# A change to a kernel

A Trainium2 kernel in raw Bass. Each change is traced through the code before it is run; then its result is given, and at the end why.

## The inputs

From the reference program:

~~~python
kernel_name = 'mk_seq_preln_d1_jaxref_r8_d4a0fb'
~~~

The reference program's inputs, by name, type and shape:

~~~text
L0_attn_x: float32 [2, 1024, 128]
L0_attn_Wq: float32 [512, 128]
L0_attn_Wk: float32 [512, 128]
L0_attn_Wv: float32 [1024, 128]
L0_attn_Wg: float32 [1024, 128]
L0_attn_Wo: float32 [128, 1024]
L0_attn_gn_weight: float32 [1024]
L0_attn_gn_bias: float32 [1024]
L0_ffn_centroids: float32 [8, 128]
L0_ffn_ln_g: float32 [8, 128]
L0_ffn_ln_b: float32 [8, 128]
L0_ffn_W1: float32 [8, 128, 512]
L0_ffn_b1: float32 [8, 512]
L0_ffn_W2: float32 [8, 512, 128]
L0_ffn_b2: float32 [8, 128]
~~~

## The kernel

This version passes the check below. Parts that the changes do not touch are left out, as marked.

~~~python
from contextlib import ExitStack
import numpy as np
import concourse.bass as bass
from concourse import mybir
F32 = mybir.dt.float32
F32R = mybir.dt.float32r
I32 = mybir.dt.int32
U32 = mybir.dt.uint32
ALU = mybir.AluOpType
ACT = mybir.ActivationFunctionType
AX = mybir.AxisListType
ds = bass.ds
P = 128
B, T, HID = 2, 1024, 128
H, D, V = 8, 64, 128
NC = T // P
HP = H // 2
E, F = 8, 512
FC = F // P
EPS = 1e-5
NTOK = B * T
NT = NTOK // P
SLOTS = NT + E - 1
SLOTW = 24
QT = NT
RING = 4
LEAD = RING + 1
LAG = LEAD + 1
PAD_ROW = 4096
_at = 0
def _col(n):
    global _at
    _at += n
    return slice(_at - n, _at)
C_ID = _col(P)
C_COS = _col(NC * D)
C_SIN = _col(NC * D)
C_GV = _col(H)
C_EPS = _col(H)
C_GCV = _col(HP * V)
C_MASK = _col(H * P)
C_PART = _col(1)
C_TRI = _col(P)
C_IOTA = _col(P)
C_SLOT = _col(SLOTW)
C_FIRST = _col(E)
C_STEP = _col(NT)
C_TOK = _col(NT)
C_ONES = _col(P)
C_ALL = _at
def constants():
    c = np.zeros((P, C_ALL), np.float32)
    i = np.arange(P)
    c[:, C_ID] = np.eye(P)
    inv = (np.float32(1.0) / np.float32(10000.0) ** (np.arange(0, D, 2, dtype=np.float32) / np.float32(D))).astype(np.float32)
    ang = np.arange(T, dtype=np.float32)[:, None] * inv[None, :]
    cos = np.concatenate([np.cos(ang), np.cos(ang)], 1)
    sin = np.concatenate([-np.sin(ang), np.sin(ang)], 1)
    c[:, C_COS] = cos.reshape(NC, P, D).transpose(1, 0, 2).reshape(P, -1)
    c[:, C_SIN] = sin.reshape(NC, P, D).transpose(1, 0, 2).reshape(P, -1)
    gamma = 1.0 - 2.0 ** (-5.0 - np.arange(H, dtype=np.float64))
    c[:, C_GV] = gamma[None, :] ** (P - i)[:, None]
    c[:, C_EPS] = D * EPS * gamma[None, :] ** (-2.0 * i)[:, None]
    for half in range(2):
        c[half * D:(half + 1) * D, C_GCV] = np.repeat(gamma[half::2] ** P, V)
    causal = (i[None, :] >= i[:, None]).astype(np.float64)
    order = [2 * p + half for half in range(2) for p in range(HP)]
    c[:, C_MASK] = (causal[:, None, :] * gamma[order][None, :, None] ** -i[:, None, None].astype(np.float64)).reshape(P, -1)
    c[:, C_TRI] = i[:, None] < i[None, :]
    c[:, C_IOTA] = i
    c[:, C_PART] = i[:, None]
    c[:, C_SLOT] = np.arange(SLOTW)
    c[:, C_FIRST] = E - np.arange(E)
    c[:, C_STEP] = P * np.arange(NT)
    tok = (np.arange(B)[None, None, :] * T + np.arange(NC)[None, :, None] * P + i[:, None, None]) + 1
    c[:, C_TOK] = tok.reshape(P, NT)
    c[:, C_ONES] = 1.0
    return c
def preln_retention_moe_kernel(nc, x_in, wqkvg_in, wo_in, gn_in, cen_in, lng_in, lnb_in,
                               w1_in, b1_in, w2_in, b2_in, const_in, out):
    ctx = ExitStack()
    with ctx:
        def sb(name, shape, dt=F32):
            return ctx.enter_context(nc.sbuf_tensor(name, shape, dt))
        def sem(name):
            return ctx.enter_context(nc.semaphore(name))
        payload = nc.dram_tensor("payload", (NTOK, 2 * HID), F32, kind="Internal").ap()
        cst = sb("cst", [P, C_ALL])
        x_all = sb("x_all", [P, B, NC, HID])
        w_raw = sb("w_raw", [P, 3072])
        w_hi = sb("w_hi", [P, 3072], F32R)
        w_lo = sb("w_lo", [P, 3072], F32R)
        wo = sb("wo", [P, H, HID])
        gn = sb("gn", [P, 2, H])
        cen = sb("cen", [P, E])
        lng = sb("lng", [P, E])
        lnb = sb("lnb", [P, E])
        w1 = sb("w1", [P, E * F])
        w2 = sb("w2", [P, E, FC, HID])
        b2_rep = sb("b2_rep", [P, E * HID])
        b1 = sb("b1", [P, E * FC])
        xn = sb("xn", [P, B, HID])
        xT_hi = sb("xT_hi", [P, B, P], F32R)
        xT_lo = sb("xT_lo", [P, B, P], F32R)
        rot = sb("rot", [P, 4, 512])
# ... lines 106 to 131 left out
        bankA, bankB, bankC, bankD = [ctx.enter_context(nc.psum_tensor(f"bank{c}", [P, 512], F32)) for c in "ABCD"]
        ring = [bankA, bankD, bankB, bankC]
        bankU = [[ctx.enter_context(nc.psum_tensor(f"bankU{b}{par}", [P, 512], F32)) for par in range(2)] for b in range(B)]
        route = sb("route", [P, 128])
        best, first, rank, tile_f, row_f = [route[:, 2 * k:2 * k + 2] for k in range(5)]
        eq, chosen, before, placed = [route[:, 16 + 16 * k:32 + 16 * k].rearrange("p (b e) -> p b e", b=B) for k in range(4)]
# ... lines 138 to 144 left out
        over = plan[:, 0:128].rearrange("p (e j) -> p e j", e=E)
        below = plan[:, 128:320].rearrange("p (k e) -> p k e", e=E)
        below2 = plan[:, 320:512].rearrange("p (k e) -> p k e", e=E)
        passed, col, empty = [plan[:, 512 + SLOTW * k:536 + SLOTW * k] for k in range(3)]
# ... lines 149 to 158 left out
        hidT = sgf[:, 2560:3584].rearrange("p (a c t) -> p a c t", a=2, c=FC)
        w1_cur = sb("w1_cur", [P, 2, F])
        w2_cur = sb("w2_cur", [P, RING, F])
        b1_cur = sb("b1_cur", [P, RING, FC])
# ... lines 163 to 172 left out
        w1_in_sem = sem("w1_in_sem")
        w2_in_sem = sem("w2_in_sem")
        b_in = [sem("b1_in_sem"), sem("b2_in_sem")]
# ... lines 176 to 195 left out
        plan_done, table_done = sem("plan_done"), sem("table_done")
# ... lines 197 to 200 left out
        ezT_mm, exT_done, w1_done, w2_done, h_mm, hid_done = (
            sem(n) for n in ("ezT_mm", "exT_done", "w1_done", "w2_done", "h_mm", "hid_done"))
        y_mm, eo_done, resid_done = (sem(n) for n in ("y_mm", "eo_done", "resid_done"))
        block = ctx.enter_context(nc.Block())
        @block.sync
        def _(sp):
            x_rows = x_in.rearrange("b (n p) d -> p b n d", p=P)
            for b in range(B):
                sp.dma_start(x_all[:, b, 0:2, :], x_rows[:, b, 0:2, :]).then_inc(x_in_sem[0], 16)
            sp.dma_start(cst[:, C_ID], const_in[:, C_ID]).then_inc(id_in, 16)
            for i in range(3):
                sp.dma_start(w_raw[:, 1024 * i:1024 * i + 1024], wqkvg_in[:, 1024 * i:1024 * i + 1024]).then_inc(w_in[i], 16)
            sp.dma_start(cst[:, P:C_GCV.start], const_in[:, P:C_GCV.start]).then_inc(c_in[0], 16)
            for b in range(B):
                sp.dma_start(x_all[:, b, 2:NC, :], x_rows[:, b, 2:NC, :]).then_inc(x_in_sem[1], 16)
            sp.dma_start(cst[:, C_GCV.start:C_ALL], const_in[:, C_GCV.start:C_ALL]).then_inc(c_in[1], 16)
            sp.dma_start(gn[:, :, :], gn_in).then_inc(small_in, 16)
            sp.dma_start(cen[:, :], cen_in).then_inc(small_in, 16)
            sp.dma_start(lng[:, :], lng_in).then_inc(small_in, 16)
            sp.dma_start(lnb[:, :], lnb_in).then_inc(small_in, 16)
            sp.dma_start(wo[:, :, :], wo_in).then_inc(wo_in_sem, 16)
            sp.dma_start(w1[:, :], w1_in).then_inc(w1_in_sem, 16)
            sp.dma_start(w2[:, :, :, :], w2_in).then_inc(w2_in_sem, 16)
            sp.dma_start(b1[:, :], b1_in).then_inc(b_in[0], 16)
            sp.dma_start(b2_rep[:, :], b2_in.partition_broadcast(P)).then_inc(b_in[1], 16)
            def store_rows(n):
                sp.wait_ge(rn_done, n)
                sp.wait_ge(rs_done, n)
                sp.dma_start(payload.rearrange("(b n p) c -> p b n c", b=B, p=P)[:, :, ds(n - 1, 1), :]
                             .rearrange("p b a c -> p b (a c)"), rows[:, :, :]).then_inc(pay_out, 16)
            with sp.Fori(1, NC + 1) as n:
                store_rows(n)
        @block.gpsimd
        def _(pool):
            chain = {"base": 0, "n": 0}
            def link(ins):
                chain["n"] += 1
                ins.then_inc(pool_chain, 1)
                pool.wait_ge(pool_chain, chain["base"] + chain["n"])
            pool.memset(half_row[:, :], -0.5).then_inc(pool_init, 1)
# ... lines 241 to 243 left out
            def rstd(out_ap, in_ap):
                return pool.tensor_tensor(out_ap, in_ap, half_row[:, 0:in_ap.shape[1]], ALU.pow)
            def rstd_heads(n, b):
                pool.wait_ge(u_var, 2 * n + b + 1)
                link(rstd(rs_u[:, b, :], ve_u[:, b, :]))
                pool.tensor_tensor(nb_u[:, b, :], mean_u[:, b, :], rs_u[:, b, :], ALU.mult).then_inc(u_rstd, 1)
            def decay_state(n, b):
                pool.wait_ge(u_mm, 2 * n + b + 1)
                pool.tensor_tensor(state[:, b, :], state[:, b, :], cst[:, C_GCV], ALU.mult).then_inc(decayed, 1)
            def rotate(n, i):
                pool.wait_ge(rot_mul, 4 * n + i + 1)
                pool.tensor_tensor(rot[:, i, :], rot[:, i, :], rot_sin[:, i % 2, :], ALU.add).then_inc(rot_add, 1)
            def gate(n, j):
                pool.wait_ge(za_done, 4 * n + j + 1)
                y = yT[:, 2 * j:2 * j + 2, :].rearrange("p h n -> p (h n)")
                pool.tensor_tensor(y, y, sg[:, ds(n % 2, 1), 2 * j:2 * j + 2, :].rearrange("p a h n -> p (a h n)"),
                                   ALU.mult).then_inc(y_done, 1)
            def weigh_keys(n, b):
                pool.wait_ge(rot_add, 4 * n + 2 * b + 2)
                pool.tensor_tensor(kg[:, b, :].rearrange("p (h d) -> p h d", h=H),
                                   rot[:, 2 * b + 1, :].rearrange("p (h d) -> p h d", h=H),
                                   cst[:, C_GV].unsqueeze(2).broadcast_to([P, H, D]), ALU.mult).then_inc(kg_done, 1)
            def step(n, prev2, prev, cur, next1, next2):
                if prev:
                    gate(n - 1, 0)
                    if cur:
                        gate(n - 1, 1)
                if next1:
                    for i in range(4):
                        rotate(n + 1, i)
                if prev:
                    gate(n - 1, 2)
                    if cur:
                        gate(n - 1, 3)
                if cur:
                    rstd_heads(n, 0)
                    if prev and next1:
                        decay_state(n, 0)
                        decay_state(n, 1)
                    rstd_heads(n, 1)
                if prev:
                    pool.wait_ge(z_var, n)
                    rstd(rs_z, tmp_z[2]).then_inc(z_rstd, 1)
                    pool.wait_ge(z_rstd, 2 * n - 1)
                    link(pool.tensor_tensor(pool_z, rs_z, rs_z, ALU.mult))
                    link(pool.tensor_tensor(pool_z, pool_z, var_z, ALU.mult))
                    link(pool.tensor_tensor(pool_z, pool_z, eps_x[:, 0:B], ALU.add))
                    rstd(rs2_z, pool_z).then_inc(z_rstd, 1)
                    if prev2:
                        pool.wait_ge(pay_out, 16 * n - 16)
                    pool.wait_ge(z2_done, n)
                    pool.tensor_tensor(rows[:, :, 0:HID], x2[:, :, :], z2[:, :, :], ALU.add).then_inc(rs_done, 1)
                if next2:
                    for b in range(B):
                        pool.wait_ge(st_mm, 2 * n + b + 1)
                        weigh_keys(n + 1, b)
            def rstd_x(i, c):
                pool.wait_ge(x_var, i + 1)
                link(rstd(rs_x[:, c], ve_x[:, c]))
                pool.tensor_tensor(nb_x[:, c], mean_x[:, c], rs_x[:, c], ALU.mult).then_inc(x_nb, 1)
            rstd_x(0, slice(0, 2 * B))
            for i in range(4):
# ... lines 306 to 322 left out
            def place(t, slot):
                pool.tensor_tensor(at[:, slot, :], table[:, ds(t, 1), :].rearrange("p a w -> p (a w)"), zero_u[:, :],
                                   ALU.add).then_inc(row_placed, 1)
            def gather(j, slot):
                pool.indirect_dma_start(out=erow[:, j, :], out_offset=None, in_=payload,
                                        in_offset=bass.IndirectOffsetOnAxis(ap=at[:, slot, 1:2], axis=0),
                                        bounds_check=last_token, oob_is_err=False).then_inc(e_in[j], 16)
            def scatter(j):
                pool.indirect_dma_start(out=out.rearrange("b t d -> (b t) d"), in_=eout[:, j, :], in_offset=None,
                                        out_offset=bass.IndirectOffsetOnAxis(ap=at[:, (j + 1) % RING, 0:1], axis=0),
                                        bounds_check=last_token, oob_is_err=False).then_inc(e_out[j], 16)
            def tile(k, j, turn, has_prev2, has_gather):
                if has_gather:
                    pool.wait_ge(resid_done, k + 1)
                    pool.wait_ge(ezT_mm, k + 2)
                if has_prev2:
                    pool.wait_ge(eo_done, k - 1)
                if not (isinstance(turn, int) and turn == 0):
                    if j > 0:
                        pool.wait_ge(e_out[j - 1], 16 * turn)
                    if j == RING - 1:
                        pool.wait_ge(e_out[j], 16 * turn)
                pool.wait_ge(row_placed, k + LEAD)
                place(k + LEAD, j)
                if has_gather:
                    gather(j, (j - 1) % RING)
                if has_prev2:
                    scatter((j - 2) % RING)
# ... lines 351 to 364 left out
            for k in range(SLOTS - 7, SLOTS):
                tile(k, k % RING, k // RING, True, k + 4 < SLOTS)
            pool.wait_ge(eo_done, SLOTS - 1)
            pool.wait_ge(e_out[(SLOTS - 5) % RING], 16 * len(range((SLOTS - 5) % RING, SLOTS - 4, RING)))
            pool.wait_ge(row_placed, SLOTS + LEAD)
            place(SLOTS + LEAD, SLOTS % RING)
            scatter((SLOTS - 2) % RING)
            pool.wait_ge(eo_done, SLOTS)
            pool.wait_ge(row_placed, SLOTS + LEAD + 1)
            scatter((SLOTS - 1) % RING)
            for j in range(RING):
                pool.wait_ge(e_out[j], 16 * len(range(j, SLOTS, RING)))
        @block.scalar
        def _(act):
            def normalise_x(n):
                if isinstance(n, int) and n == 0:
                    act.wait_ge(x_nb, 1)
                else:
                    act.wait_ge(xT_mm, n)
                for b in range(B):
                    a = act.activation(xn[:, b, :], x_all[:, b, ds(n, 1), :].rearrange("p a d -> p (a d)"), ACT.Identity,
                                       scale=rs_x[:, ds(n * B + b, 1)], bias=nb_x[:, ds(n * B + b, 1)])
                a.then_inc(xn_done, 1)
            def x_high(n):
                act.wait_ge(xT_mm, n + 1)
                act.activation(xT_hi[:, :, :].rearrange("p b t -> p (b t)"), bankU[0][1][:, 0:B * P], ACT.Copy).then_inc(xT_hi_done, 1)
            def normalise_heads(n, b):
                act.wait_ge(u_rstd, 2 * n + b + 1)
                for h in range(H):
                    a = act.activation(z[:, b, h * V:(h + 1) * V], bankU[b][h % 2][:, (h // 2) * V:(h // 2 + 1) * V], ACT.Identity,
                                       scale=rs_u[:, b, h:h + 1], bias=nb_u[:, b, h:h + 1])
                a.then_inc(z_done, 1)
            def open_gate(n, prev2):
                for j in range(4):
                    act.wait_ge(g_mm, 4 * n + j + 1)
                    if prev2:
                        act.wait_ge(y_done, 4 * n - 7 + j)
                    act.activation(sg[:, ds(n % 2, 1), 2 * j:2 * j + 2, :].rearrange("p a h n -> p (a h n)"),
                                   ring[j][:, :], ACT.Silu).then_inc(sg_done, 1)
            def weigh_heads(n, j):
                act.wait_ge(zT_mm, 4 * n + 1 + j)
                for h in (2 * j, 2 * j + 1):
                    a = act.activation(yT[:, h, :], bankU[j // 2][j % 2][:, (h % 2) * 256:(h % 2) * 256 + 256], ACT.Identity,
                                       scale=gn[:, 0, h:h + 1], bias=gn[:, 1, h:h + 1])
                a.then_inc(za_done, 1)
            def copy_z2(n, bank):
                act.wait_ge(z2T_mm, n + 1)
                act.activation(z2T[:, :, :].rearrange("p b t -> p (b t)"), bank[:, 0:B * P], ACT.Copy).then_inc(z2T_done, 1)
            def copy_logits(n, bank):
                act.wait_ge(lg_mm, n + 1)
                act.activation(logit[:, :, :].rearrange("p b e -> p (b e)"), bank[:, 256:256 + B * E], ACT.Copy).then_inc(lg_done, 1)
            def copy_v(n):
                for i in range(4):
                    act.wait_ge(v_mm, 4 * n + i + 1)
                    act.activation(v_sb[:, i // 2, 512 * (i % 2):512 * (i % 2) + 512], ring[i][:, :], ACT.Copy).then_inc(v_done, 1)
            def copy_qk(n):
                for i in range(4):
                    act.wait_ge(qkT_mm, 4 * n + i + 1)
                    act.activation(qkT[:, i, :], ring[i][:, :], ACT.Copy).then_inc(qkT_done, 1)
            def step(n, prev2, prev, cur, next1, next2):
                if prev:
                    for j in range(4):
                        weigh_heads(n - 1, j)
                        if j == 1 and not cur:
                            copy_logits(n - 2, bankB)
                if next1:
                    open_gate(n + 1, prev)
                if next2:
                    normalise_x(n + 2)
                if cur:
                    normalise_heads(n, 0)
                if next1:
                    copy_v(n + 1)
                if prev and next1:
                    copy_z2(n - 1, bankU[0][0])
                if next2:
                    x_high(n + 2)
                if next1:
                    copy_qk(n + 1)
                if prev and next1:
                    copy_logits(n - 1, bankU[0][0])
                if cur:
                    normalise_heads(n, 1)
                if not next1:
                    copy_z2(n - 1, bankB)
                if not cur:
                    copy_logits(n - 1, bankB)
            for i in range(3):
                act.wait_ge(w_in[i], 16)
                act.activation(w_hi[:, 1024 * i:1024 * i + 1024], w_raw[:, 1024 * i:1024 * i + 1024], ACT.Copy).then_inc(w_hi_done, 1)
                if i == 0:
                    normalise_x(0)
                elif i == 1:
                    x_high(0)
            normalise_x(1)
            open_gate(0, False)
            copy_v(0)
            x_high(1)
            copy_qk(0)
            act.wait_ge(x_nb, 2)
            act.wait_ge(small_in, 64)
            step(0, False, False, True, True, True)
            step(1, False, True, True, True, True)
            with act.Fori(2, NC - 2) as n:
                step(n, True, True, True, True, True)
            step(NC - 2, True, True, True, True, False)
            step(NC - 1, True, True, True, False, False)
            step(NC, True, True, False, False, False)
            act.wait_ge(plan_done, 1)
            act.wait_ge(w1_in_sem, 16)
            def fetch_w1(k, j):
                e = act.value_load(expert_i[0:1, ds(k, 1)], min_val=0, max_val=E - 1)
                act.activation(w1_cur[:, j % 2, :], w1[:, ds(e * F, F)], ACT.Copy).then_inc(w1_done, 1)
            def tile(k, j, has_prev2, has_next2):
                act.wait_ge(w2_done, k + 1)
                if has_prev2:
                    act.wait_ge(y_mm, k - 1)
                act.wait_ge(h_mm, k + 1)
                for c in range(FC):
                    a = act.activation(hidT[:, j % 2, c, :], bankU[0][j % 2][:, c * P:(c + 1) * P], ACT.Relu,
                                       bias=b1_cur[:, j, c:c + 1])
                a.then_inc(hid_done, 1)
                if has_next2:
                    fetch_w1(k + 2, j)
            fetch_w1(0, 0)
            fetch_w1(1, 1)
            for j in range(RING):
                tile(j, j, j >= 2, True)
            with act.Fori(1, (SLOTS - 3) // RING) as m:
                for j in range(RING):
                    tile(m * RING + j, j, True, True)
            for j in range(3):
                tile(SLOTS - 3 + j, j, True, j < 1)
        @block.tensor
        def _(pe):
            def split3(out_ap, l_hi, l_lo, r_hi, r_lo):
                pe.matmul(out_ap, l_hi, r_hi, start=True, stop=False)
                pe.matmul(out_ap, l_hi, r_lo, start=False, stop=False)
                return pe.matmul(out_ap, l_lo, r_hi, start=False, stop=True)
            def x_turn(n):
                pe.wait_ge(xn_done, n + 1)
                for b in range(B):
                    mm = pe.transpose(bankU[0][1][:, b * P:(b + 1) * P], xn[:, b, :], ident)
                mm.then_inc(xT_mm, 1)
            def project_qk(n, free, values):
                pe.wait_ge(xT_lo_done, n + 1)
                for i in range(4):
                    pe.wait_ge(free, values[i])
                    s = slice(1024 + 512 * (i % 2), 1536 + 512 * (i % 2))
                    split3(ring[i][:, :], xT_hi[:, i // 2, :], xT_lo[:, i // 2, :], w_hi[:, s], w_lo[:, s]).then_inc(qk_mm, 1)
            def project_g(n, prev3):
                pe.wait_ge(xT_lo_done, n + 1)
                for j in range(4):
                    if not (isinstance(n, int) and n == 0):
                        pe.wait_ge(rot_mul, 4 * n + j + 1)
                        if j == 0 and prev3:
                            pe.wait_ge(rank_read, n - 2)
                    for c in (2 * j, 2 * j + 1):
                        s = slice(c * P, (c + 1) * P)
                        mm = split3(ring[j][:, (c % 2) * 256:(c % 2) * 256 + 256], w_hi[:, s], w_lo[:, s],
                                    xT_hi[:, :, :].rearrange("p b t -> p (b t)"), xT_lo[:, :, :].rearrange("p b t -> p (b t)"))
                    mm.then_inc(g_mm, 1)
            def project_v(n, prev3, prev2, prev):
                for i in range(4):
                    if not prev:
                        pe.wait_ge(rot_mul, 4 * n + i + 1)
                    elif i == 0:
                        if prev2:
                            pe.wait_ge(x2_done, n - 1)
                        else:
                            pe.wait_ge(sg_done, 4 * n + 1)
                    elif i >= 2:
                        pe.wait_ge(st_done, 2 * n - 3 + i)
                    elif prev3:
                        pe.wait_ge(ids_add, n - 2)
                    else:
                        pe.wait_ge(sg_done, 4 * n + 2)
                    s = slice(2048 + 512 * (i % 2), 2560 + 512 * (i % 2))
                    split3(ring[i][:, :], xT_hi[:, i // 2, :], xT_lo[:, i // 2, :], w_hi[:, s], w_lo[:, s]).then_inc(v_mm, 1)
            def turn_z(n, logits_read, has_x):
                pe.wait_ge(z_done, 2 * n + 2)
                for j in range(4):
                    if j == 0 and logits_read is not None:
                        pe.wait_ge(lg_done, logits_read)
                    if j == 1 and has_x:
                        pe.wait_ge(xT_lo_done, n + 3)
                    for h in (2 * j, 2 * j + 1):
                        for b in range(B):
                            c = (h % 2) * 256 + b * P
                            mm = pe.transpose(bankU[j // 2][j % 2][:, c:c + P], z[:, b, h * V:(h + 1) * V], ident)
                    mm.then_inc(zT_mm, 1)
            def turn_qk(n):
                for i in range(4):
                    pe.wait_ge(rot_add, 4 * n + i + 1)
                    pe.wait_ge(v_done, 4 * n + i + 1)
                    for p in range(HP):
                        mm = pe.transpose(ring[i][:, p * P:(p + 1) * P], rot[:, i, p * P:(p + 1) * P], ident)
                    mm.then_inc(qkT_mm, 1)
            def rank_tokens(n, bank):
                pe.wait_ge(chosen_done, n + 1)
                o = bank[:, 0:B * E]
                pe.matmul(o, cst[:, C_TRI], chosen.rearrange("p b e -> p (b e)"), start=True, stop=False)
                pe.matmul(o, cst[:, C_ONES], before.rearrange("p b e -> p (b e)"), start=False, stop=True).then_inc(rank_mm, 1)
            def spread_tokens(n):
                pe.wait_ge(one_done, n + 1)
                for b in range(B):
                    mm = pe.matmul(bankD[:, 0:P], one_tile[:, b, :, :].rearrange("p e q -> p (e q)"), one_row[:, b, :],
                                   start=(b == 0), stop=(b == B - 1))
                mm.then_inc(ids_mm, 1)
            def scores(n, b):
                pe.wait_ge(qkT_done, 4 * n + 2 * b + 2)
                for h in range(H):
                    par, p = h % 2, h // 2
                    q = qkT[par * D:(par + 1) * D, 2 * b, p * P:(p + 1) * P]
                    k = qkT[par * D:(par + 1) * D, 2 * b + 1, p * P:(p + 1) * P]
                    mm = pe.matmul(ring[2 * b + par][:, p * P:(p + 1) * P], k, q, start=True, stop=True)
                    if h >= H - 2:
                        mm.then_inc(sc_mm, 1)
            def project_out_pair(n, j):
                if j % 2 == 0:
                    pe.wait_ge(y_done, 4 * n + j // 2 + 1)
                else:
                    pe.wait_ge(y_dve, j // 2 + 1)
                for h in (2 * j, 2 * j + 1):
                    for b in range(B):
                        mm = pe.matmul([bankC, bankU[0][0]][b][:, 0:HID], yT[:, h, b * P:(b + 1) * P], wo[:, h, :],
                                       start=(h == 0), stop=(h == H - 1))
                return mm
            def project_out(n):
                pe.wait_ge(y_done, 4 * n + 4)
                for b in range(B):
                    for h in range(H):
                        mm = pe.matmul(bankA[:, b * HID:(b + 1) * HID], yT[:, h, b * P:(b + 1) * P], wo[:, h, :],
                                       start=(h == 0), stop=(h == H - 1))
                mm.then_inc(wo_mm, 1)
# ... lines 600 to 615 left out
            def update_state(n, b):
                pe.wait_ge(kg_done, 2 * n + b + 1)
                pe.wait_ge(sg_done, 4 * n + 7 + b)
                for h in range(H):
                    par, p = h % 2, h // 2
                    mm = pe.matmul([bankB, bankC][b][par * D:(par + 1) * D, p * V:(p + 1) * V],
                                   kg[:, b, h * D:(h + 1) * D], v_sb[:, b, h * V:(h + 1) * V], start=True, stop=True)
                mm.then_inc(st_mm, 1)
            def turn_z2(n, bank):
                pe.wait_ge(z2_done, n + 1)
                for b in range(B):
                    mm = pe.transpose(bank[:, b * P:(b + 1) * P], z2[:, b, :], ident)
                mm.then_inc(z2T_mm, 1)
            def logits(n, bank):
                pe.wait_ge(z2T_done, n + 1)
                for b in range(B):
                    mm = pe.matmul(bank[:, 256 + b * E:256 + (b + 1) * E], z2T[:, b, :], cen[:, :], start=True, stop=True)
                mm.then_inc(lg_mm, 1)
            def step(n, prev2, prev, cur, next1, next2):
# ... lines 635 to 679 left out
                if next1:
# ... lines 681 to 683 left out
                    if prev:
                        pe.wait_ge(z_done, 2 * n + 1)
                        turn_z2(n - 1, bankU[0][0])
                elif cur:
                    pe.wait_ge(sc_done, 4 * n + 3)
                    turn_z2(n - 1, bankB)
                else:
                    pe.wait_ge(lg_done, n - 1)
                    turn_z2(n - 1, bankB)
# ... lines 693 to 700 left out
                if next1 and prev:
                    logits(n - 1, bankU[0][0])
            pe.wait_ge(id_in, 16)
            x_turn(0)
# ... lines 705 to 715 left out
            pe.wait_ge(wo_in_sem, 16)
            step(1, False, True, True, True, True)
            with pe.Fori(2, NC - 2) as n:
                step(n, True, True, True, True, True)
            step(NC - 2, True, True, True, True, False)
            step(NC - 1, True, True, True, False, False)
            step(NC, True, True, False, False, False)
            pe.wait_ge(chosen_done, NC)
            for i, a in enumerate((before, chosen)):
                mm = pe.matmul(bankC[:, 0:E], cst[:, C_ONES], a[:, B - 1, :], start=(i == 0), stop=(i == 1))
            mm.then_inc(totals_mm, 1)
            pe.wait_ge(x2_done, NC)
            rank_tokens(NC - 1, bankA)
            pe.wait_ge(ids_add, NC - 1)
            spread_tokens(NC - 1)
            pe.wait_ge(plan_done, 1)
            pe.wait_ge(ids_add, NC)
            pe.matmul(bankC[:, 0:SLOTW], ids[:, :], slot_col[:, :], start=True, stop=True).then_inc(slots_mm, 1)
            def turn_rows(k, j, turn):
                pe.wait_ge(e_in[j], 16 * (turn + 1))
                if not (isinstance(k, int) and k < 2):
                    pe.wait_ge(exT_done, k - 1)
                pe.transpose([bankA, bankB][j % 2][:, 0:P], erow[:, j, HID:2 * HID], ident).then_inc(ezT_mm, 1)
            def first_layer(k, j):
                pe.wait_ge(w1_done, k + 1)
                pe.wait_ge(exT_done, k + 1)
                if not (isinstance(k, int) and k < 2):
                    pe.wait_ge(hid_done, k - 1)
                for c in range(FC):
                    mm = pe.matmul(bankU[0][j % 2][:, c * P:(c + 1) * P], w1_cur[:, j % 2, c * P:(c + 1) * P], exT[:, j % 2, :],
                                   start=True, stop=True)
                mm.then_inc(h_mm, 1)
            def second_layer(k, j):
                pe.wait_ge(hid_done, k + 1)
                if not (isinstance(k, int) and k < 2):
                    pe.wait_ge(eo_done, k - 1)
                for c in range(FC):
                    mm = pe.matmul(bankU[1][j % 2][:, 0:HID], hidT[:, j % 2, c, :], w2_cur[:, j, c * HID:(c + 1) * HID],
                                   start=(c == 0), stop=(c == FC - 1))
                mm.then_inc(y_mm, 1)
            def tile(k, j, turn, has_prev, has_next2):
                first_layer(k, j)
                if has_next2:
                    turn_rows(k + 2, (j + 2) % RING, turn + (j + 2) // RING)
                if has_prev:
                    second_layer(k - 1, (j - 1) % RING)
            turn_rows(0, 0, 0)
            turn_rows(1, 1, 0)
            for j in range(RING):
                tile(j, j, 0, j > 0, True)
            with pe.Fori(1, (SLOTS - 3) // RING) as m:
                for j in range(RING):
                    tile(m * RING + j, j, m, True, True)
            for j in range(3):
                tile(SLOTS - 3 + j, j, SLOTS // RING, True, j < 1)
            second_layer(SLOTS - 1, (SLOTS - 1) % RING)
        @block.vector
        def _(eng):
            chain = {"base": 0, "n": 0}
            def link(ins):
                chain["n"] += 1
                ins.then_inc(dve, 1)
                eng.wait_ge(dve, chain["base"] + chain["n"])
            def merge_stats(st, mean, tmp):
                eng.tensor_tensor(tmp[0], st[:, :, 1], st[:, :, 4], ALU.subtract)
                eng.tensor_tensor(tmp[1], st[:, :, 2], st[:, :, 5], ALU.add)
                link(eng.tensor_tensor(tmp[2], st[:, :, 1], st[:, :, 4], ALU.add))
                eng.tensor_scalar(mean, tmp[2], -0.5, None, ALU.mult)
                link(eng.tensor_tensor(tmp[0], tmp[0], tmp[0], ALU.mult))
                link(eng.scalar_tensor_tensor(out=tmp[1], in0=tmp[0], scalar=P / 4.0, in1=tmp[1], op0=ALU.mult, op1=ALU.add))
            def x_low(n):
                eng.wait_ge(xT_hi_done, n + 1)
                eng.tensor_tensor(xT_lo[:, :, :].rearrange("p b t -> p (b t)"), bankU[0][1][:, 0:B * P],
                                  xT_hi[:, :, :].rearrange("p b t -> p (b t)").bitcast(F32), ALU.subtract).then_inc(xT_lo_done, 1)
            def rotate(n, i, prev):
                eng.wait_ge(qk_mm, 4 * n + i + 1)
                src = ring[i][:, :].rearrange("p (h d) -> p h d", h=H)
                cos = cos_t[:, ds(n, 1), :].broadcast_to([P, H, D])
                if i % 2 and prev:
                    eng.wait_ge(kg_done, 2 * n - 1 + i // 2)
                eng.tensor_tensor(rot[:, i, :].rearrange("p (h d) -> p h d", h=H), src, cos, ALU.mult)
                if i >= 2:
                    eng.wait_ge(rot_add, 4 * n + i - 1)
                swapped = ring[i][:, :].rearrange("p (h s d) -> p h s d", h=H, s=2)[:, :, ::-1, :]
                sin = sin_t[:, ds(n, 1), :].rearrange("p a (s d) -> p a s d", s=2).broadcast_to([P, H, 2, D // 2])
                eng.tensor_tensor(rot_sin[:, i % 2, :].rearrange("p (h s d) -> p h s d", h=H, s=2), swapped, sin,
                                  ALU.mult).then_inc(rot_mul, 1)
            def head_stats(n, b):
                eng.wait_ge(u_mm, 2 * n + b + 1)
                for h in range(H):
                    ins = eng.bn_stats(st_u[:, b, h, :], bankU[b][h % 2][:, (h // 2) * V:(h // 2 + 1) * V])
                link(ins)
                merge_stats(st_u[:, b, :, :], mean_u[:, b, :], tmp_u)
                eng.scalar_tensor_tensor(out=ve_u[:, b, :], in0=tmp_u[1], scalar=1.0 / V, in1=cst[:, C_EPS],
                                         op0=ALU.mult, op1=ALU.add).then_inc(u_var, 1)
            def gate(n, j):
                eng.wait_ge(za_done, 4 * n + j + 1)
                y = yT[:, 2 * j:2 * j + 2, :].rearrange("p h n -> p (h n)")
                eng.tensor_tensor(y, y, sg[:, n % 2, 2 * j:2 * j + 2, :].rearrange("p h n -> p (h n)"), ALU.mult).then_inc(y_dve, 1)
            def state_add(n, b, has_prev):
                eng.wait_ge(st_mm, 2 * n + b + 1)
                bank = [bankB, bankC][b]
                if has_prev:
                    eng.wait_ge(decayed, 2 * n - 2 + b + 1)
                    ins = eng.tensor_tensor(state[:, b, :], bank[:, :], state[:, b, :], ALU.add)
                else:
                    ins = eng.tensor_copy(state[:, b, :], bank[:, :])
                ins.then_inc(st_done, 1)
            def per_token(ap, n):
                return ap.unsqueeze(2).broadcast_to([P, B, n])
            def place_tokens(n, bank):
                eng.wait_ge(rank_mm, n + 1)
                eng.tensor_tensor(placed, bank[:, 0:B * E].rearrange("p (b e) -> p b e", b=B), chosen,
                                  ALU.mult).then_inc(rank_read, 1)
                eng.wait_ge(rank_read, n + 1)
                link(eng.tensor_reduce(rank, placed, AX.X, ALU.add))
# ... lines 832 to 839 left out
                eng.tensor_tensor(one_tile[:, :, :, :], placed.unsqueeze(3).broadcast_to([P, B, E, QT]),
                                  same_tile.unsqueeze(2).broadcast_to([P, B, E, QT]), ALU.mult).then_inc(one_done, 1)
            def add_tokens(n):
                eng.wait_ge(ids_mm, n + 1)
                eng.tensor_tensor(ids[:, :], ids[:, :], bankD[:, 0:P], ALU.add).then_inc(ids_add, 1)
            def choose(n):
                eng.wait_ge(lg_done, n + 1)
                link(eng.tensor_tensor(before[:, 0, :], before[:, 1, :], chosen[:, 1, :], ALU.add))
                link(eng.tensor_reduce(best, logit[:, :, :], AX.X, ALU.max))
                link(eng.tensor_tensor(eq, logit[:, :, :], per_token(best, E), ALU.is_ge))
                link(eng.tensor_tensor(eq, eq, cst[:, C_FIRST].unsqueeze(1).broadcast_to([P, B, E]), ALU.mult))
                link(eng.tensor_reduce(first, eq, AX.X, ALU.max))
                link(eng.tensor_tensor(chosen, eq, per_token(first, E), ALU.is_equal))
                eng.tensor_tensor(before[:, 1, :], before[:, 0, :], chosen[:, 0, :], ALU.add).then_inc(chosen_done, 1)
                eng.wait_ge(chosen_done, n + 1)
            def step(n, prev2, prev, cur, next1, next2):
                if cur:
                    for i in range(4):
                        eng.wait_ge(sc_mm, 4 * n + i + 1)
                        eng.tensor_tensor(prob[:, i // 2, i % 2, :], ring[i][:, :], mask_t[:, i % 2, :], ALU.mult).then_inc(sc_done, 1)
                if not cur:
                    gate(n - 1, 1)
                if prev2:
                    choose(n - 2)
                if not cur:
                    gate(n - 1, 3)
                if next1:
                    for i in range(4):
                        rotate(n + 1, i, True)
                if prev2 and (next1 or not cur):
                    place_tokens(n - 2, bankA)
                if cur:
                    head_stats(n, 0)
                    head_stats(n, 1)
                if prev2 and next1:
                    add_tokens(n - 2)
                if cur and not next1:
                    place_tokens(n - 2, bankC)
                if prev:
                    eng.wait_ge(wo_mm, n)
                    if cur:
                        eng.tensor_tensor(x2[:, :, :], x_all[:, :, ds(n - 1, 1), :].rearrange("p b a d -> p b (a d)"),
                                          bankA[:, 0:B * HID].rearrange("p (b d) -> p b d", b=B), ALU.add).then_inc(x2_done, 1)
                    else:
                        for b in range(B):
                            ins = eng.tensor_tensor(x2[:, b, :], x_all[:, b, n - 1, :], [bankC, bankU[0][0]][b][:, 0:HID], ALU.add)
                        ins.then_inc(x2_done, 1)
                    eng.wait_ge(x2_done, n)
                    for b in range(B):
                        ins = eng.bn_stats(st_z[:, b, :], x2[:, b, :])
                    link(ins)
                    merge_stats(st_z, mean_z, tmp_z)
                    eng.tensor_scalar(var_z, tmp_z[1], 1.0 / P, None, ALU.mult)
                    eng.tensor_scalar(tmp_z[2], tmp_z[1], 1.0 / P, EPS, ALU.mult, ALU.add).then_inc(z_var, 1)
                if next1:
                    state_add(n, 0, prev)
                    state_add(n, 1, prev)
                if prev:
                    eng.wait_ge(z_rstd, 2 * n - 1)
                    for b in range(B):
                        ins = eng.tensor_scalar(z2[:, b, :], x2[:, b, :], mean_z[:, b:b + 1], rs_z[:, b:b + 1], ALU.add, ALU.mult)
                    ins.then_inc(z2_done, 1)
                    eng.wait_ge(z2_done, n)
                    if prev2:
                        eng.wait_ge(pay_out, 16 * n - 16)
                    eng.wait_ge(z_rstd, 2 * n)
                    for b in range(B):
                        ins = eng.tensor_scalar(rows[:, b, HID:2 * HID], z2[:, b, :], rs2_z[:, b:b + 1], None, ALU.mult)
                    ins.then_inc(rn_done, 1)
                if cur and not next1:
                    add_tokens(n - 2)
                if next2:
                    x_low(n + 2)
            def x_stats(i, n0, n1):
                eng.wait_ge(x_in_sem[i], 16 * B)
                for n in range(n0, n1):
                    for b in range(B):
                        ins = eng.bn_stats(st_x[:, n * B + b, :], x_all[:, b, n, :])
                link(ins)
                c = slice(n0 * B, n1 * B)
                merge_stats(st_x[:, c, :], mean_x[:, c], [t[:, c] for t in tmp_x])
                eng.tensor_scalar(ve_x[:, c], tmp_x[1][:, c], 1.0 / P, EPS, ALU.mult, ALU.add).then_inc(x_var, 1)
            eng.memset(eps_x, EPS)
            eng.memset(ids[:, :], 0.0)
# ... lines 924 to 935 left out
            x_stats(1, 2, NC)
            x_low(1)
            step(0, False, False, True, True, True)
            step(1, False, True, True, True, True)
            links = 5 + 4 + 2 * 4 + 6
            base = chain["n"]
            with eng.Fori(2, NC - 2) as n:
                chain.update(base=(n - 2) * links + base, n=0)
                step(n, True, True, True, True, True)
                assert chain["n"] == links, chain["n"]
            chain.update(base=(NC - 4) * links + base, n=0)
            step(NC - 2, True, True, True, True, False)
            step(NC - 1, True, True, True, False, False)
            step(NC, True, True, False, False, False)
            choose(NC - 1)
            add_tokens(NC - 2)
            eng.wait_ge(totals_mm, 1)
            link(eng.tensor_tensor(over, bankC[:, 0:E].unsqueeze(2).broadcast_to([P, E, QT]),
                                   cst[:, C_STEP].unsqueeze(1).broadcast_to([P, E, QT]), ALU.is_gt))
            link(eng.tensor_reduce(ntile, over, AX.X, ALU.add))
            eng.tensor_scalar(spare, ntile, -1.0, float(QT), ALU.mult, ALU.add)
            link(eng.tensor_tensor_scan(tile_end, ntile, zero8, 0.0, ALU.add, ALU.add))
            place_tokens(NC - 1, bankA)
            link(eng.tensor_tensor(below, tile_end.unsqueeze(1).broadcast_to([P, SLOTW, E]),
                                   cst[:, C_SLOT].unsqueeze(2).broadcast_to([P, SLOTW, E]), ALU.is_le))
            eng.tensor_reduce(passed, below, AX.X, ALU.add)
            link(eng.tensor_tensor(below2, below, spare.unsqueeze(1).broadcast_to([P, SLOTW, E]), ALU.mult))
            eng.tensor_scalar(expert_i[:, :], passed[0:1, :], float(E - 1), None, ALU.min)
            link(eng.tensor_reduce(col, below2, AX.X, ALU.add))
            link(eng.tensor_tensor(col, col, cst[:, C_SLOT], ALU.add))
            eng.tensor_scalar(slot_col[:, :], col, cst[:, C_PART], None, ALU.is_equal).then_inc(plan_done, 1)
            add_tokens(NC - 1)
            eng.wait_ge(slots_mm, 1)
            link(eng.tensor_scalar(empty, bankC[:, 0:SLOTW], 0.0, float(PAD_ROW), ALU.is_equal, ALU.mult))
            eng.tensor_scalar(table[:, 0:SLOTW, 1], bankC[:, 0:SLOTW], -1.0, 0.0, ALU.add, ALU.max)
            eng.scalar_tensor_tensor(out=table[:, LAG:LAG + SLOTW, 0], in0=bankC[:, 0:SLOTW], scalar=-1.0, in1=empty, op0=ALU.add,
                                     op1=ALU.add).then_inc(table_done, 1)
            eng.wait_ge(w2_in_sem, 16)
            for s in b_in:
                eng.wait_ge(s, 16)
            def take_rows(k, j, turn, e):
                eng.wait_ge(ezT_mm, k + 1)
                eng.tensor_scalar(exT[:, j % 2, :], [bankA, bankB][j % 2][:, 0:P], lng[:, ds(e, 1)], lnb[:, ds(e, 1)],
                                  ALU.mult, ALU.add).then_inc(exT_done, 1)
                if not (isinstance(k, int) and k < RING):
                    eng.wait_ge(eo_done, k - 3)
                eng.wait_ge(e_in[j], 16 * (turn + 1))
                eng.tensor_tensor(resid[:, j, :], erow[:, j, 0:HID], b2_rep[:, ds(e * HID, HID)], ALU.add).then_inc(resid_done, 1)
            def fetch_w2(j, e):
                eng.tensor_copy(w2_cur[:, j, :], w2[:, :, :, :].rearrange("p e c d -> p (e c d)")[:, ds(e * F, F)])
                eng.tensor_copy(b1_cur[:, j, :], b1[:, ds(e * FC, FC)]).then_inc(w2_done, 1)
            def finish(k, j):
                eng.wait_ge(y_mm, k + 1)
                eng.wait_ge(resid_done, k + 1)
                eng.tensor_tensor(eout[:, j, :], bankU[1][j % 2][:, 0:HID], resid[:, j, :], ALU.add).then_inc(eo_done, 1)
            def expert(k):
                return eng.value_load(expert_i[0:1, ds(k, 1)], min_val=0, max_val=E - 1)
            def tile(k, j, turn, has_prev, has_next2, stored=None):
                if has_next2:
                    e = expert(k + 2)
                    take_rows(k + 2, (j + 2) % RING, turn + (j + 2) // RING, e)
                if stored is not None and j > 0:
                    eng.wait_ge(e_out[j - 1], stored)
                if stored is not None and j == RING - 1:
                    eng.wait_ge(e_out[j], stored)
                if has_prev:
                    finish(k - 1, (j - 1) % RING)
                if has_next2:
                    fetch_w2((j + 2) % RING, e)
            eng.wait_ge(plan_done, 1)
            for j in range(2):
                e = expert(j)
                fetch_w2(j, e)
                take_rows(j, j, 0, e)
            for j in range(RING):
                tile(j, j, 0, j > 0, True)
            with eng.Fori(1, (SLOTS - 3) // RING) as m:
                for j in range(RING):
                    tile(m * RING + j, j, m, True, True, 16 * m)
            for j in range(3):
                tile(SLOTS - 3 + j, j, SLOTS // RING, True, j < 1, 16 * (SLOTS // RING))
            eng.wait_ge(e_out[2], 16 * (SLOTS // RING))
            finish(SLOTS - 1, (SLOTS - 1) % RING)
def kernel(L0_attn_x, L0_attn_Wq, L0_attn_Wk, L0_attn_Wv, L0_attn_Wg, L0_attn_Wo, L0_attn_gn_weight, L0_attn_gn_bias,
           L0_ffn_centroids, L0_ffn_ln_g, L0_ffn_ln_b, L0_ffn_W1, L0_ffn_b1, L0_ffn_W2, L0_ffn_b2):
    import concourse.bacc as bacc
    from concourse.bass_utils import run_bass_kernel_spmd
    def a(v):
        return np.asarray(v)
    c = np.ascontiguousarray
    ins = {
        "x": c(a(L0_attn_x)),
        "wqkvg": c(np.concatenate([a(w) for w in (L0_attn_Wg, L0_attn_Wq, L0_attn_Wk, L0_attn_Wv)], 0).T),
        "wo": c(a(L0_attn_Wo).reshape(HID, H, V).transpose(2, 1, 0)),
        "gn": c(np.stack([a(L0_attn_gn_weight), a(L0_attn_gn_bias)]).reshape(2, H, V).transpose(2, 0, 1)),
        "cen": c(a(L0_ffn_centroids).T),
        "lng": c(a(L0_ffn_ln_g).T),
        "lnb": c(a(L0_ffn_ln_b).T),
        "w1": c(a(L0_ffn_W1).transpose(1, 0, 2).reshape(HID, E * F)),
        "b1": c(a(L0_ffn_b1).reshape(E, FC, P).transpose(2, 0, 1).reshape(P, E * FC)),
        "w2": c(a(L0_ffn_W2).reshape(E, FC, P, HID).transpose(2, 0, 1, 3)),
        "b2": c(a(L0_ffn_b2).reshape(-1)),
        "constants": constants(),
    }
    nc = bacc.Bacc("TRN2", target_bir_lowering=False, num_devices=1)
    args = [nc.dram_tensor(f"in_{n}", v.shape, mybir.dt.from_np(v.dtype), kind="ExternalInput").ap() for n, v in ins.items()]
    out = nc.dram_tensor("out", (B, T, HID), F32, kind="ExternalOutput").ap()
    preln_retention_moe_kernel(nc, *args, out)
    r = run_bass_kernel_spmd(nc, [{f"in_{n}": v for n, v in ins.items()}], core_ids=[0])
    return r.results[0]["out"]
~~~

## The check

Each version is built for the chip and then run in the instruction-level simulator with its race detector on. The run must end, and the outputs must be finite and agree with the reference within bounds. A version can fail by a data race, a semaphore race, a deadlock, NaN or inf, wrong values, a read of memory that it has not written, or a refusal by the build. The simulator fills memory that was never written with NaN and refuses most reads of bytes that still belong to an earlier tile.

## Change 1, to the kernel above

~~~diff
--- before.py
+++ after.py
@@ -26,7 +26,6 @@
 RING = 4
 LEAD = RING + 1
 LAG = LEAD + 1
-PAD_ROW = 4096
 _at = 0
 def _col(n):
     global _at
@@ -40,6 +39,7 @@
 C_GCV = _col(HP * V)
 C_MASK = _col(H * P)
 C_PART = _col(1)
+C_PAD = _col(1)
 C_TRI = _col(P)
 C_IOTA = _col(P)
 C_SLOT = _col(SLOTW)
@@ -69,6 +69,7 @@
     c[:, C_TRI] = i[:, None] < i[None, :]
     c[:, C_IOTA] = i
     c[:, C_PART] = i[:, None]
+    c[:, C_PAD] = NTOK + i[:, None]
     c[:, C_SLOT] = np.arange(SLOTW)
     c[:, C_FIRST] = E - np.arange(E)
     c[:, C_STEP] = P * np.arange(NT)
@@ -471,30 +472,27 @@
             step(NC - 1, True, True, True, False, False)
             step(NC, True, True, False, False, False)
             act.wait_ge(plan_done, 1)
-            act.wait_ge(w1_in_sem, 16)
-            def fetch_w1(k, j):
+            for w in (w1_in_sem, w2_in_sem, b_in[0]):
+                act.wait_ge(w, 16)
+            def fetch_weights(k, j):
                 e = act.value_load(expert_i[0:1, ds(k, 1)], min_val=0, max_val=E - 1)
-                act.activation(w1_cur[:, j % 2, :], w1[:, ds(e * F, F)], ACT.Copy).then_inc(w1_done, 1)
-            def tile(k, j, has_prev2, has_next2):
-                act.wait_ge(w2_done, k + 1)
+                act.activation(w1_cur[:, j % 2, :], w1[:, ds(e * F, F)], ACT.Copy)
+                act.activation(b1_cur[:, j, :], b1[:, ds(e * FC, FC)], ACT.Copy).then_inc(w1_done, 1)
+                act.activation(w2_cur[:, j, :], w2[:, :, :, :].rearrange("p e c d -> p (e c d)")[:, ds(e * F, F)],
+                               ACT.Copy).then_inc(w2_done, 1)
+            def tile(k, j, has_prev2):
                 if has_prev2:
                     act.wait_ge(y_mm, k - 1)
                 act.wait_ge(h_mm, k + 1)
-                for c in range(FC):
-                    a = act.activation(hidT[:, j % 2, c, :], bankU[0][j % 2][:, c * P:(c + 1) * P], ACT.Relu,
-                                       bias=b1_cur[:, j, c:c + 1])
-                a.then_inc(hid_done, 1)
-                if has_next2:
-                    fetch_w1(k + 2, j)
-            fetch_w1(0, 0)
-            fetch_w1(1, 1)
+                fetch_weights(k + 2, (j + 2) % RING)
+            fetch_weights(0, 0)
+            fetch_weights(1, 1)
             for j in range(RING):
-                tile(j, j, j >= 2, True)
+                tile(j, j, j >= 2)
             with act.Fori(1, (SLOTS - 3) // RING) as m:
                 for j in range(RING):
-                    tile(m * RING + j, j, True, True)
-            for j in range(3):
-                tile(SLOTS - 3 + j, j, True, j < 1)
+                    tile(m * RING + j, j, True)
+            tile(SLOTS - 3, 0, True)
         @block.tensor
         def _(pe):
             def split3(out_ap, l_hi, l_lo, r_hi, r_lo):
@@ -746,6 +744,7 @@
                                    start=True, stop=True)
                 mm.then_inc(h_mm, 1)
             def second_layer(k, j):
+                pe.wait_ge(w2_done, k + 1)
                 pe.wait_ge(hid_done, k + 1)
                 if not (isinstance(k, int) and k < 2):
                     pe.wait_ge(eo_done, k - 1)
@@ -966,13 +965,11 @@
             eng.tensor_scalar(slot_col[:, :], col, cst[:, C_PART], None, ALU.is_equal).then_inc(plan_done, 1)
             add_tokens(NC - 1)
             eng.wait_ge(slots_mm, 1)
-            link(eng.tensor_scalar(empty, bankC[:, 0:SLOTW], 0.0, float(PAD_ROW), ALU.is_equal, ALU.mult))
+            link(eng.tensor_scalar(empty, bankC[:, 0:SLOTW], 0.0, cst[:, C_PAD], ALU.is_equal, ALU.mult))
             eng.tensor_scalar(table[:, 0:SLOTW, 1], bankC[:, 0:SLOTW], -1.0, 0.0, ALU.add, ALU.max)
             eng.scalar_tensor_tensor(out=table[:, LAG:LAG + SLOTW, 0], in0=bankC[:, 0:SLOTW], scalar=-1.0, in1=empty, op0=ALU.add,
                                      op1=ALU.add).then_inc(table_done, 1)
-            eng.wait_ge(w2_in_sem, 16)
-            for s in b_in:
-                eng.wait_ge(s, 16)
+            eng.wait_ge(b_in[1], 16)
             def take_rows(k, j, turn, e):
                 eng.wait_ge(ezT_mm, k + 1)
                 eng.tensor_scalar(exT[:, j % 2, :], [bankA, bankB][j % 2][:, 0:P], lng[:, ds(e, 1)], lnb[:, ds(e, 1)],
@@ -981,9 +978,15 @@
                     eng.wait_ge(eo_done, k - 3)
                 eng.wait_ge(e_in[j], 16 * (turn + 1))
                 eng.tensor_tensor(resid[:, j, :], erow[:, j, 0:HID], b2_rep[:, ds(e * HID, HID)], ALU.add).then_inc(resid_done, 1)
-            def fetch_w2(j, e):
-                eng.tensor_copy(w2_cur[:, j, :], w2[:, :, :, :].rearrange("p e c d -> p (e c d)")[:, ds(e * F, F)])
-                eng.tensor_copy(b1_cur[:, j, :], b1[:, ds(e * FC, FC)]).then_inc(w2_done, 1)
+            def hidden(k, j, has_prev2):
+                eng.wait_ge(w1_done, k + 1)
+                if has_prev2:
+                    eng.wait_ge(y_mm, k - 1)
+                eng.wait_ge(h_mm, k + 1)
+                for c in range(FC):
+                    ins = eng.tensor_scalar(hidT[:, j % 2, c, :], bankU[0][j % 2][:, c * P:(c + 1) * P], b1_cur[:, j, c:c + 1], 0.0,
+                                            ALU.add, ALU.max)
+                ins.then_inc(hid_done, 1)
             def finish(k, j):
                 eng.wait_ge(y_mm, k + 1)
                 eng.wait_ge(resid_done, k + 1)
@@ -991,8 +994,9 @@
             def expert(k):
                 return eng.value_load(expert_i[0:1, ds(k, 1)], min_val=0, max_val=E - 1)
             def tile(k, j, turn, has_prev, has_next2, stored=None):
+                e = expert(k + 2) if has_next2 else None
+                hidden(k, j, stored is not None or j >= 2)
                 if has_next2:
-                    e = expert(k + 2)
                     take_rows(k + 2, (j + 2) % RING, turn + (j + 2) // RING, e)
                 if stored is not None and j > 0:
                     eng.wait_ge(e_out[j - 1], stored)
@@ -1000,13 +1004,8 @@
                     eng.wait_ge(e_out[j], stored)
                 if has_prev:
                     finish(k - 1, (j - 1) % RING)
-                if has_next2:
-                    fetch_w2((j + 2) % RING, e)
-            eng.wait_ge(plan_done, 1)
             for j in range(2):
-                e = expert(j)
-                fetch_w2(j, e)
-                take_rows(j, j, 0, e)
+                take_rows(j, j, 0, expert(j))
             for j in range(RING):
                 tile(j, j, 0, j > 0, True)
             with eng.Fori(1, (SLOTS - 3) // RING) as m:
~~~

### Trace

1. The diff, hunk by hunk.
- `PAD_ROW = 4096` goes. `C_PAD = _col(1)` enters after `C_PART` and is filled with `NTOK + i[:, None]`, so `C_ALL` grows by one column.
- ACT: the waits now cover `w1_in_sem`, `w2_in_sem` and `b_in[0]`. `fetch_weights` writes `w1_cur`, `b1_cur` (`w1_done`) and `w2_cur` (`w2_done`). The Relu loop leaves ACT, and the tail is one `tile(SLOTS - 3, 0, True)`.
- PE: `second_layer` gains `pe.wait_ge(w2_done, k + 1)`.
- DVE: `empty` multiplies by `cst[:, C_PAD]`. The waits on `w2_in_sem`, `b_in[0]` and `plan_done` go. `hidden` writes `hidT` from `bankU[0]`, `fetch_w2` goes, and `expert(k + 2)` is loaded before `hidden`.

2. Trip counts. SLOTS = 16 + 8 - 1 = 23, and `(SLOTS - 3) // RING` = 5, so m runs 1..4. ACT fetches 0 and 1 first, tiles 0..3 fetch 2..5, the loop (tiles 4..19) fetches 6..21, and tile 20 fetches 22. Every semaphore ends at 23. PE's largest wait is `w1_done` 23 in `first_layer(22)` and `w2_done` 23 in `second_layer(22)`. DVE runs `hidden` for 0..22. The counts meet.

3. Are the weight slots free when ACT overwrites them? `w1_cur[:, j % 2]` for k+2 shares its slot with k, and `act.wait_ge(h_mm, k + 1)` covers `first_layer(k)`. `w2_cur` and `b1_cur` slot (j+2)%4 last held k-2. At k=2, slot 0, `y_mm` >= 1 means `second_layer(0)` is over, and that had waited `hid_done` >= 1, so `hidden(0)` had read `b1_cur`. At k=10, `y_mm` >= 9 covers tile 8 alike. At k=20, `y_mm` >= 19 covers tile 18. Tiles 0 and 1 fill fresh slots 2 and 3. These overwrites are ordered.

4. Are `hidT` and `bankU[0]` ordered with a new engine on them? `hidden(k)` waits `y_mm` >= k-1, which ends the reads of `hidT[:, j % 2]` by `second_layer(k-2)`. It waits `h_mm` >= k+1 for its bank, and `first_layer(k+2)` waits `hid_done` >= k+1 before rewriting it. The flag `stored is not None or j >= 2` is false only for k=0 and 1. `hidT` overlays `sgf`; ACT's last gate writes precede its `w1_done`, and the gates' readers precede the final projection and so `h_mm`. No PSUM bank is met by two engines unordered here.

5. Is the new DVE operand form legal? The input is one PSUM tensor, the output is SBUF, `b1_cur[:, j, c:c+1]` is a [P, 1] pointer and 0.0 an immediate. The Trainium skill (DVE scalar operands) gives both as operand kinds, with an immediate being fp32 whatever the other scalar's dtype. max(h + b1, 0) equals the former Relu. `0.0, cst[:, C_PAD]` mixes them in the other order, which that page does not forbid. `b1_cur` is ready by `eng.wait_ge(w1_done, k + 1)`.

6. Does the removed `plan_done` wait expose `expert_i`? DVE passes `eng.wait_ge(slots_mm, 1)` first. PE raises `slots_mm` after its own `pe.wait_ge(plan_done, 1)`, so the order survives by way of PE. `b2_rep` keeps `eng.wait_ge(b_in[1], 16)`, while `w2` and `b1` are now read by ACT only, behind its own waits.

7. Can the new order lock? Take k=4. `hidden(4)` needs `y_mm` 3, `w1_done` 5 and `h_mm` 5. `first_layer(4)` needs `exT_done` 5, given by `take_rows(4)` in DVE tile 2, and `hid_done` 3 from DVE tile 2. `second_layer(2)`, in PE tile 3, needs `w2_done` 3, `hid_done` 3 and `eo_done` 1, all earlier. `turn_rows(6)` follows `first_layer(4)` and needs `exT_done` 5 and the gather of tile 6, issued in Pool tile 2 after `resid_done` 3, `ezT_mm` 4 and `eo_done` 1. `take_rows(6)` waits `ezT_mm` 7 after that. `finish(3)` needs `y_mm` 4, and `second_layer(3)` needs `hid_done` 4 from DVE tile 3. Nothing waits on its own successor. At the tail, `hidden(22)` precedes `finish(21)` and `finish(22)`, and PE issues `first_layer(22)` before `second_layer(21)`. There is no cycle.

8. Is `C_PAD` loaded? It lies after `C_GCV.start`, so the last `const_in` DMA (`c_in[1]`) carries it together with `C_PART` and `C_SLOT`, which the same DVE code already reads. All later columns shift by name. Growth is 4 bytes per partition.

9. What row does a padded position now get? `ids` holds token + 1 (`C_TOK` ends in `+ 1`), so a filled position gives row = value - 1. An empty position has bankC = 0, so `empty` = 2048 + p and `table[..., 0]` = 0 - 1 + 2048 + p = 2047 + p. Formerly it was 4095. For p = 1..127 the row is 2048..2174, past the output. For p = 0 it is 2047, which is NTOK - 1, the last real token. The definition of `last_token` is left out, but row 2047 must pass that bound, since a real token's scatter uses it.

10. Is position 0 ever empty? A used tile fills from position 0, so only a wholly unused slot qualifies. The used count is the sum of ceil(n_e / 128) over 8 experts with total 2048, from 16 to 23, reaching 23 only when the experts' shortfalls add up to 7 tiles. Typical routing gives about 20. Take 20: for slot 20, all eight `tile_end` <= 20, `passed` = 8, `expert_i` = 7, the spares sum to 128 - 20 = 108, and `col` = 20 + 108 = 128. `slot_col` compares with partitions 0..127 and finds none, so the whole bankC column is 0. Slots 20, 21 and 22 are empty and all carry row 2047 at p = 0.

11. What lands there? The gather index is max(0 - 1, 0) = 0, so `erow` partition 0 holds token 0's payload. `finish` writes token 0's row through expert 7 into `eout`, and `scatter` stores it to flat row 2047, which is out[1, 1023]. The real token 2047 belongs to a used slot, issued earlier. Pool's `e_out` waits leave the latest scatters in flight together, so the stray writes to that row are not all ordered with each other. They carry the same value, and at least the last lands well after most used slots. The row ends as finite data of another token.

12. Weighing. The move of weights and Relu between engines holds in slots, counts and order. The pad row is off by one on partition 0: `NTOK + p - 1` names a real row whenever a slot is unused, which ordinary routing makes nearly certain. The forecast is wrong values in output row 2047. A detector that follows the dynamic scatter rows could report the overlapping DRAM writes first, which is the lesser possibility.

Verdict before the run: it gives wrong values (chance of passing: 5 in 100).

### Result

The version failed with a data race.

~~~text
RaceCondition: Single-core race (core 0)
WRITE(out) without proper synchronization with prior op WRITE(out) that updates e_out3 to 80, but this WRITE only waited on e_out3 >= 64. Both are SDMA packets (numbered per (queue, engine) ring, over the whole run, in the order their producers registered them): prior is packet #42 on SWDGE queue 0 (qPoolDynamic) engine 0; current is packet #43 on SWDGE queue 0 (qPoolDynamic) engine 0: same ring (engine 0), but no packet from #42 up to (not including) #43 carries DMB or WB, and a bit on the later packet itself orders nothing before it. Remedy: DMB or WB on the earlier packet (or one between th [cut]
Prior Instruction I-562 :  PL DMACopy out=[dt.float32@out_set:[[128, 2048], [1, 128]]] in=[dt.float32@sg_set+1408:[[4096, 128], [1, 128]], dt.uint32@at_set:[[8, 128], [1, 1]], R[Pool_val_2047_398]] queue=qPoolDynamic mode=Copy oob_is_err=False cce_op=AluOpType.bypass single_packet=False ant_dge_precooked=False  update:S[e_out3]+=16
Current Instruction I-567 :  PL DMACopy out=[dt.float32@out_set:[[128, 2048], [1, 128]]] in=[dt.float32@sg_set+1024:[[4096, 128], [1, 128]], dt.uint32@at_set+2:[[8, 128], [1, 1]], R[Pool_val_2047_398]] queue=qPoolDynamic mode=Copy oob_is_err=False cce_op=AluOpType.bypass single_packet=False ant_dge_precooked=False  update:S[e_out0]+=16
~~~

## Trying a fix

Step 9's off-by-one in `C_PAD`, with steps 10 to 12. `e_out3` at 80 is the scatter of slot 19, `e_out0` that of slot 20, and the register bound is 2047, so row 2047 passes. Every padded row must exceed that bound, partition 0 included; the message is cut.

~~~diff
--- before.py
+++ after.py
@@ -70,5 +70,5 @@
     c[:, C_IOTA] = i
     c[:, C_PART] = i[:, None]
-    c[:, C_PAD] = NTOK + i[:, None]
+    c[:, C_PAD] = NTOK + 1 + i[:, None]
     c[:, C_SLOT] = np.arange(SLOTW)
     c[:, C_FIRST] = E - np.arange(E)
~~~

An empty position now gets row 2048 + p, from 2048 to 2175, all above the bound 2047 and exact in fp32, so scatters 19 and 20 share no row of `out`. Counts and space are unchanged. Scatters 21 and 22 and the final comparison lie beyond the reported race, so a fault in the moved weights could still show there, but steps 3, 4 and 7 order those accesses. Chance of passing: 91 in 100.

The patched version passed the check.

The patched version passes, so the race is gone and the scatters of slots 21 and 22 and the final comparison hold too; it was not run on a chip. The run does not show whether slot 19 was unused or held token 2047. The patch cures the fault: the stray store is dropped instead of being ordered by another wait. It gives up no overlap and no part of the change.

## Why change 1 failed

By the Trainium skill (DMA: Bandwidth & Descriptors), a later DMA is ordered after an earlier one's write only by a wait on its completion semaphore, even on one ring. Before the change, `PAD_ROW = 4096` gave row 4095, so padded rows were dropped and needed no wait. A chip would be harmed: row 2047 can receive token 0's result through expert 7, whatever the order among the strays (not run).

The trace in hindsight. Steps 9 to 11 reached the cause, but step 12 ranked its effects wrongly. It called overlapping DRAM writes "the lesser possibility", although the race detector runs during the simulation, while values are compared with the reference on the outputs. Step 11 had noted that the stray writes "are not all ordered with each other" and passed on with "They carry the same value"; equal data does not order two writes.

A count would have settled it. Its own example of 20 used slots leaves slots 20, 21 and 22 on row 2047. Slot 20's scatter is issued in Pool tile 22, slot 21's after `pool.wait_ge(eo_done, SLOTS - 1)`, and no wait between them covers slot 20's `e_out[0]` at 96. That pair already races; the run reported 19 and 20, one pair earlier.

Step 11's "at least the last lands well after most used slots" does hold. Before the scatter in tile 22, Pool has waited for `e_out[0]` and `e_out[1]` at 80 and for `e_out[2]` and `e_out[3]` at 64, which covers slots 0 to 17. The wait for `e_out[2]` at 80 comes after that scatter, so slots 18 and 19 are left out, the latter being the earlier one of the reported pair. The wrong value that the trace forecast has the same cause, and the patched version does not have it.

To carry over. When a padding index for a bounds-checked scatter changes, compute it after every added offset for every partition, the lowest value included, and compare it with the bound; if any value lands in range, list which scatters share that row and whether a completion wait separates them, since a race can be reported before any value is compared.
